# A change to a kernel

A Trainium2 kernel in Tile. Each change is traced through the code before it is run; then its result is given, and at the end why.

## The kernel

This version passes the check below. Parts that the changes do not touch are left out, as marked.

~~~python
from contextlib import ExitStack
import concourse.bass as bass
import concourse.tile as tile
from concourse import mybir
from concourse.bass import ds
from concourse.masks import make_identity
from concourse._compat import with_exitstack
F32 = mybir.dt.float32
BF16 = mybir.dt.bfloat16
I32 = mybir.dt.int32
AF = mybir.ActivationFunctionType
ALU = mybir.AluOpType
AX = mybir.AxisListType
ENG = mybir.EngineType
PSUM = bass.MemoryType.PSUM
P = 128
T = 11
U = 4
W = 64
S = 64
F = 512
D = 128
HEADS = 4
EPS = 1e-5
SLOPE = 0.2
CH = D // HEADS
# ... lines 27 to 41 left out
):
    nc = tc.nc
    N = x.shape[0]
# ... lines 45 to 47 left out
    assert E % T == 0 and E % SUP == 0 and x.shape[1] == D and H == 2 * D
    R = E // T
    NF, tail = divmod(R, P)
    sizes = [P] * NF + [tail] * (tail > 0)
    NCH = len(sizes)
    NB = -(-N // P)
    NS = -(-NB // 2)
    NA = max(N + W, NB * D)
    def grouped(most):
        made, n0 = [], 0
        while n0 < N:
            nb = min(most, (N - n0) // P)
            made.append((n0, P, nb) if nb else (n0, N - n0, 1))
            n0 += P * nb if nb else N - n0
        return made
    groups, duos = grouped(4), grouped(2)
    assert len(duos) == NS or (len(duos) == NS + 1 and duos[-2][2] == 1)
    done_at = [min(NCH, -(-(n0 + rows * nb) * NCH // N) + LATE) for n0, rows, nb in groups]
    const = ctx.enter_context(tc.tile_pool(name="const", bufs=1))
    dram = ctx.enter_context(tc.tile_pool(name="dram", bufs=1, space=bass.MemoryType.DRAM))
    edge_stack = ctx.enter_context(ExitStack())
    edge_pool = edge_stack.enter_context(tc.tile_pool(name="edges", bufs=1))
    setup = ctx.enter_context(ExitStack())
    setup_pool = setup.enter_context(tc.tile_pool(name="setup", bufs=1))
# ... lines 72 to 82 stand in the diff
    t3d = dram.tile([N + W, 2 * HEADS], F32)
    adj = dram.tile([NS, P, NB * 2 * P], BF16)
    ea_rows = edge_attr.rearrange("(r t) d -> r (t d)", t=T)
    def store(table, t, n0, rows, nb, eng=nc.sync):
        eng.dma_start(table[n0 : n0 + rows * nb].rearrange("(b p) d -> p b d", p=rows), t[:rows, :nb, :])
    def gather(to, table, index, t, K):
        nc.gpsimd.indirect_dma_start(
            out=to, out_offset=None, in_=table,
            in_offset=bass.IndirectOffsetOnAxis(ap=index[:K, t : t + 1], axis=0))
# ... lines 92 to 95 left out
    ident = const.tile([P, P], F32)
    make_identity(nc, ident)
# ... lines 98 to 103 left out
    w0i = const.tile([1, NCH], I32)
    bad = const.tile([1, 3], F32)
    slow = const.tile([1, 1], I32)
    xn = const.tile([P, NB, D], F32)
    degc = const.tile([P, 2 * NS], F32)
    def load_x(eng):
        for n0, rows, nb in groups:
            eng.dma_start(xn[:rows, n0 // P : n0 // P + nb, :],
                          x[n0 : n0 + rows * nb].rearrange("(b p) d -> p b d", p=rows))
    todo_dma = []
    def later(to, of, odd=False):
        todo_dma.append((to, of, odd))
    def flush_dma(eng):
        for to, of, odd in todo_dma:
# ... lines 118 to 123 left out
    def load(ap, shape, name, pool=const):
        t = pool.tile(shape, F32, name=name)
        later(t, ap)
        return t
# ... lines 128 to 222 left out
    def prepare_chunks(prep, pps):
# ... lines 224 to 226 left out
        ends = prep.tile([P, 2, NCH], F32, name="ends")
# ... lines 228 to 232 left out
        for k, op, res in ((0, ALU.min, w0b), (1, ALU.max, w1b)):
# ... lines 234 to 258 left out
        for (n0, rows, nb), at in zip(groups, done_at):
# ... lines 260 to 273 left out
    def transposed(pool, pps, t, rows, nb, name, G=4):
# ... lines 275 to 282 left out
    def layernorm(pool, t, to, rows, nb):
        st = pool.tile([P, 4, 6], F32, name="st")
        mv = pool.tile([P, 4, 2], F32, name="mv")
        for b in range(nb):
            nc.vector.bn_stats(st[:rows, b, :], t[:rows, b, :])
        for b in range(nb):
            nc.vector.bn_aggr(mv[:rows, b, :], st[:rows, b, :])
        yield
        rs = pool.tile([P, 4], F32, name="rs")
        nc.scalar.activation(rs[:rows, :nb], mv[:rows, :nb, 1], AF.Sqrt, bias=eps[:rows])
        yield
        nc.vector.reciprocal(rs[:rows, :nb], rs[:rows, :nb])
        for b in range(nb):
            nc.vector.tensor_scalar(to[:rows, b, :], t[:rows, b, :], mv[:rows, b, 0:1], rs[:rows, b : b + 1],
                                    op0=ALU.subtract, op1=ALU.mult)
        yield
    def update(pool, po, n0, rows, nb, plus=None, G=4):
        xb = xn[:, n0 // P : n0 // P + nb, :]
        t = pool.tile([P, G, D], F32, name="res")
        nc.vector.tensor_add(t[:rows, :nb], po[:rows, :nb], (xb if plus is None else plus)[:rows, :nb])
        yield from layernorm(pool, t, xb, rows, nb)
        return xb
# ... lines 305 to 311 left out
    def node0(agg, pool, pps, n0, rows, nb, G=4):
# ... lines 313 to 317 left out
        xb = xn[:, b0 : b0 + nb, :]
# ... lines 319 to 333 left out
        xb = yield from update(pool, po, n0, rows, nb, m, G)
# ... lines 335 to 345 left out
    def node1(acc, parts, pool, pps, n0, rows, nb):
# ... lines 347 to 356 left out
        rec = pool.tile([P, F], F32, name="rec")
# ... lines 358 to 377 left out
        xb = xn[:, b0 : b0 + nb, :]
# ... lines 379 to 387 left out
        xb = yield from update(pool, po, n0, rows, nb, m)
# ... lines 389 to 395 left out
        v = pool.tile([P, 4, D], F32, name="res")
        for b in range(nb):
            nc.vector.scalar_tensor_tensor(v[:rows, b, :], beV[:rows], degc[:rows, b0 + b : b0 + b + 1], pv[:rows, b, :],
                                           op0=ALU.mult, op1=ALU.add)
        yield
        if parts is None:
            store(t2, v, n0, rows, nb)
            vT = yield from transposed(pool, pps, v, rows, nb, "vT")
            nc.vector.tensor_copy(acc[:, 0, cols], vT[:, :n])
        else:
            to = [p[:, b0 : b0 + nb, :] for p in parts]
# ... lines 407 to 409 left out
            yield from split(to, v, v, rows, nb)
    def node2(acc, al, pool, pps, n0, rows, nb, G=4, hT=None):
# ... lines 412 to 418 left out
        nc.gpsimd.tensor_add(m[:rows, :nb], xn[:rows, b0 : b0 + nb, :], c2b[:rows].unsqueeze(1).to_broadcast([rows, nb, D]))
        yield
        po = pps.tile([P, 4, D], F32, name="na")
        for b in range(nb):
# ... lines 423 to 428 stand in the diff
            nc.tensor.matmul(ph[:rows, b, :], xT[:, b * rows : (b + 1) * rows], Wgs, start=True, stop=True)
        yield
        if keep:
            hs = acc[:, 0, n0 : n0 + nb * D].rearrange("p (b d) -> p b d", d=D)
        else:
            hs = pool.tile([P, G, HW], F32, name="hs")
        nc.scalar.copy(hs[:rows, :nb, :D], ph[:rows, :nb])
        yield
        for k in range(2):
            pr = pool.tile([P, G, D], F32, name="pr")
            nc.vector.tensor_mul(pr[:rows, :nb], hs[:rows, :nb, :D],
                                 att[:rows, k : k + 1, :].to_broadcast([rows, nb, D]))
            nc.vector.tensor_reduce(al[:rows, k, b0 : b0 + nb, :],
                                    pr[:rows, :nb].rearrange("p b (h c) -> p b h c", h=HEADS), AX.X, ALU.add)
        if keep:
            for c, of in ((slice(0, D), hs), (slice(D, HW), al[:, 0, b0 : b0 + nb, :])):
# ... lines 445 to 451 stand in the diff
        nc.vector.tensor_scalar(neg, al[:, 0], -1.0, None, op0=ALU.mult)
        lastrows = N - (NB - 1) * P
        for k, a in enumerate((al[:, 0], neg)):
            if NB > 1:
                nc.vector.tensor_reduce(ends[:, k, :], a[:, : NB - 1].rearrange("p b h -> p h b"), AX.X, ALU.max)
                nc.vector.tensor_max(ends[:lastrows, k, :], ends[:lastrows, k, :], a[:lastrows, NB - 1, :])
            else:
                nc.vector.memset(ends[:, k, :], -3.0e38)
                nc.vector.tensor_copy(ends[:lastrows, k, :], a[:lastrows, 0, :])
        pe = pps.tile([P, P], F32, name="na")
        nc.tensor.transpose(pe[: 2 * HEADS, :], ends.rearrange("p k h -> p (k h)"), ident)
        end = one.tile([2 * HEADS, 1], F32, name="end")
        nc.vector.tensor_reduce(end, pe[: 2 * HEADS, :], AX.X, ALU.max)
        pe = pps.tile([P, P], F32, name="na")
        nc.tensor.transpose(pe[:, : 2 * HEADS], end.to_broadcast([2 * HEADS, P]), ident[: 2 * HEADS, : 2 * HEADS])
        endb = one.tile([P, 2, HEADS], F32, name="endb")
        nc.vector.tensor_copy(endb.rearrange("p k h -> p (k h)"), pe[:, : 2 * HEADS])
        mid = one.tile([P, HEADS], F32, name="mid")
# ... lines 470 to 472 left out
    def shift3(acc, al, one, pool, pps):
        hn = acc[:, 2, 0 : NB * D].rearrange("p (b d) -> p b d", d=D)
        for n0, rows, nb in groups:
            nc.scalar.dma_start(hn[:rows, n0 // P : n0 // P + nb, :],
                                t3[n0 : n0 + rows * nb, 0:D].rearrange("(b p) d -> p b d", p=rows))
        endb, mid = middle(al, one, pps)
        ad = one.tile([P, NB, 2 * HEADS], F32, name="ad")
# ... lines 480 to 483 left out
        for n0, rows, nb in groups:
# ... lines 485 to 494 left out
        for n0, rows, nb in groups:
# ... lines 496 to 498 left out
            nc.vector.tensor_mul(
                m[:rows, :nb].rearrange("p b (h c) -> p b h c", h=HEADS),
                hn[:rows, b0 : b0 + nb].rearrange("p b (h c) -> p b h c", h=HEADS),
                es[:rows, b0 : b0 + nb, :].unsqueeze(3).to_broadcast([rows, nb, HEADS, D // HEADS]))
            pt = pps.tile([P, F], F32, name="na")
            for b in range(nb):
                nc.tensor.transpose(pt[:, b * rows : (b + 1) * rows], m[:rows, b, :], ident[:rows, :rows])
            nc.scalar.copy(acc[:, 1, n0 : n0 + n], pt[:, :n])
            pd = pps.tile([P, F], F32, name="na")
            for b in range(nb):
                nc.tensor.transpose(pd[:HEADS, b * rows : (b + 1) * rows], es[:rows, b0 + b, :], ident[:rows, :rows])
            nc.scalar.copy(acc[:HEADS, 0, n0 : n0 + n], pd[:HEADS, :n])
    def node3(acc, pool, pps, n0, rows, nb):
        n = rows * nb
        cols = slice(n0, n0 + n)
        rec = pool.tile([HEADS, F], F32, name="rec")
        nc.vector.reciprocal(rec[:, :n], acc[:HEADS, 0, cols])
        yield
        pr = pps.tile([P, F], F32, name="na")
        nc.tensor.matmul(pr[:, :n], sel, rec[:, :n], start=True, stop=True)
        yield
        oT = pool.tile([P, F], F32, name="oT")
        nc.vector.tensor_mul(oT[:, :n], acc[:, 1, cols], pr[:, :n])
        yield
        po = pps.tile([P, 4, D], F32, name="na")
        for b in range(nb):
            nc.tensor.transpose(po[:rows, b, :], oT[:, b * rows : (b + 1) * rows], ident)
# ... lines 526 to 532 stand in the diff
        nc.vector.tensor_mul(o[:rows, :nb], o[:rows, :nb], gb[1])
        nc.vector.tensor_add(o[:rows, :nb], o[:rows, :nb], gb[2])
# ... lines 535 to 542 stand in the diff
    def general():
        with ExitStack() as st:
            gp = st.enter_context(tc.tile_pool(name="gacc", bufs=1))
            acc = gp.tile([P, 3, NA], F32, name="gacc")
            for k in range(3):
                nc.vector.memset(acc[:, k, :], 0.0)
            load_x(nc.scalar)
            wide = gp.tile([P, F], F32, name="wide")
            nc.gpsimd.iota(wide, pattern=[[1, F]], base=0, channel_multiplier=0,
                           allow_small_or_imprecise_dtypes=True)
            src_i = gp.tile([P, NCH, T], I32, name="src_i")
            dst_i = gp.tile([P, NCH, T], I32, name="dst_i")
            chunked(src_i, src, 0)
            chunked(dst_i, dst, -1)
            row_i = gp.tile([P, NCH], I32, name="row_i")
            nc.gpsimd.iota(row_i, pattern=[[P, NCH]], base=0, channel_multiplier=1)
            nc.vector.tensor_scalar(row_i, row_i, float(R - 1), None, op0=ALU.min)
            def edges(name, rows_of):
                with tc.tile_pool(name=f"{name}s", bufs=1) as ep, \
                        tc.tile_pool(name=f"{name}sp", bufs=1, space=PSUM) as eps, \
                        tc.For_i(0, NCH, 1) as c:
                    index = ep.tile([P, T], I32, name="index")
                    nc.vector.tensor_copy(index, src_i[:, ds(c, 1), :].rearrange("p c t -> p (c t)"))
                    node = ep.tile([P, T], F32, name="node")
                    nc.vector.tensor_copy(node, dst_i[:, ds(c, 1), :].rearrange("p c t -> p (c t)"))
                    ri = ep.tile([P, 1], I32, name="ri")
                    nc.vector.tensor_copy(ri, row_i[:, ds(c, 1)])
                    sums = rows_of(ep, eps, index, node, ri)
                    for b in range(0, N, F):
# ... lines 572 to 586 left out
            def nodes(name, fn):
                with tc.tile_pool(name=f"{name}g", bufs=1) as pool, \
                        tc.tile_pool(name=f"{name}gp", bufs=2, space=PSUM) as pps:
                    for g in groups:
                        drain(fn(pool, pps, *g))
            def after0(pool, pps, n0, rows, nb):
# ... lines 593 to 596 left out
                cols = slice(n0, n0 + rows * nb)
                agg = pool.tile([P, F], F32, name="agg")
                nc.vector.tensor_copy(agg[:, : rows * nb], acc[:, 1, cols])
                nc.vector.memset(acc[:, 0:2, cols], 0.0)
                yield from node0(agg, pool, pps, n0, rows, nb)
            def rows0(ep, eps, index, node, ri):
                g = ep.tile([P, T, D], F32, name="g")
                for t in range(T):
                    gather(g[:, t, :], x, index, t, P)
                return [(0, P, [lambda t: ones, lambda t: g[:, t, :]])]
            def rows1(ep, eps, index, node, ri):
                ea = ep.tile([P, T, D], F32, name="ea")
                gather(ea.rearrange("p t d -> p (t d)"), ea_rows, ri, 0, P)
                g = ep.tile([P, T, H], F32, name="g1")
                for t in range(T):
                    gather(g[:, t, :], t1, index, t, P)
                for t in range(T):
                    pt = eps.tile([P, P], F32, name="tp")
                    nc.tensor.transpose(pt, ea[:, t, :], ident)
# ... lines 616 to 621 left out
                return [(0, P, [lambda t: g[:, t, 0:P], lambda t: g[:, t, P:H], lambda t: ea[:, t, :]])]
            def rows2(ep, eps, index, node, ri):
                g = ep.tile([P, T, D], F32, name="g")
                for t in range(T):
# ... lines 626 to 632 stand in the diff
                nc.vector.tensor_scalar(node_i, node, 0.0, None, op0=ALU.max)
                d = ep.tile([P, T, 2 * HEADS], F32, name="d3")
# ... lines 635 to 641 stand in the diff
                gh = g[:, :, :D].rearrange("p t (h c) -> p t h c", h=HEADS)
                nc.vector.tensor_mul(gh, gh, e.unsqueeze(3).to_broadcast([P, T, HEADS, D // HEADS]))
                return [(1, P, [lambda t: g[:, t, :D]]), (0, HEADS, [lambda t: e[:, t, :]])]
            edges("g0", rows0)
# ... lines 646 to 652 left out
            with tc.tile_pool(name="g3o", bufs=1) as one, tc.tile_pool(name="g3op", bufs=2, space=PSUM) as pps:
                drain(shift3(acc, al, one, one, pps))
            edges("g3", rows3)
            nodes("g3", lambda *a: node3(acc, *a))
    def fast():
        def value(c, *engines):
            return nc.values_load(w0i[0:1, c : c + 1], engines=list(engines), min_val=0, max_val=N - 1,
                                  skip_runtime_bounds_check_because="it is the least of some nodes' numbers")
        class Nodes:
            def __init__(self, fn, which, at):
                self.fn, self.left, self.now = fn, list(zip(which, at)), None
            def step(self, c, n):
                for _ in range(n):
                    if self.now is None:
                        if not self.left or self.left[0][1] > c + 1:
                            return
                        self.now = self.fn(*self.left.pop(0)[0])
# ... lines 670 to 673 left out
            def rest(self):
# ... lines 675 to 683 left out
        def onehot(ep, c, bufs=2):
            K = sizes[c]
# ... lines 686 to 694 left out
        def product(ps, parts, a, lo, hi, n):
            for k in range(lo, hi):
                b, part = divmod(k, 3)
                nc.tensor.matmul(ps[:, :n], parts[part][:, b, :], a(b)[:, :n], start=k == 0, stop=k == 3 * NB - 1)
        def dense0(stack):
            NSUP = E // SUP
            LO = 2 * NB
# ... lines 702 to 706 left out
            with tc.tile_pool(name="d0e", bufs=1) as ep:
                fi = ep.tile([1, NSUP], I32, name="fi")
                ff = ep.tile([1, NSUP], F32, name="ff")
                with nc.allow_non_contiguous_dma(reason="one element a stretch of edges"):
# ... lines 711 to 713 left out
                with tc.tile_pool(name="d0ep", bufs=1, space=PSUM) as pps:
                    pt = [pps.tile([P, F], F32, name=f"na{a}") for a in range(0, NSUP, F)]
                    for k, a in enumerate(range(0, NSUP, F)):
                        n = min(F, NSUP - a)
                        nc.tensor.matmul(pt[k][:, :n], ones[0:1, :], ff[:, a : a + n], start=True, stop=True)
                        nc.scalar.copy(firsts[:, a : a + n], pt[k][:, :n])
            with tc.tile_pool(name="d0o", bufs=1) as one, tc.tile_pool(name="d0", bufs=1) as ep, \
                    tc.tile_pool(name="d0n", bufs=1) as pool, \
                    tc.tile_pool(name="d0b", bufs=2, space=PSUM) as bps, \
# ... lines 723 to 728 stand in the diff
                    n = ep.tile([P, 2], F32, name="n1", bufs=2)
                    less = ep.tile([P, NSUP], F32, name="less")
                    for k in range(2):
                        nc.vector.tensor_scalar(less, firsts, nodes_of[:, 2 * sb + k : 2 * sb + k + 1], None,
                                                op0=ALU.is_lt, op1=ALU.add, accum_out=n[:, k : k + 1])
                    nc.vector.tensor_scalar(n, n, -1.0, 0.0, op0=ALU.add, op1=ALU.max)
                    at1[sb] = ep.tile([P, 2], I32, name="at1", bufs=3)
                    nc.vector.tensor_scalar(at1[sb], n, float(SUP), None, op0=ALU.mult)
                    sup[sb] = ep.tile([P, 2, SUP], I32, name="sup", bufs=2)
                    for k in range(2):
                        gather(sup[sb][:, k, :], dst_e, at1[sb], k, P)
                def find(sb):
                    n = ep.tile([P, 2], F32, name="n2", bufs=2)
                    less = ep.tile([P, NSUP], F32, name="less")
                    for k in range(2):
                        nc.vector.scalar_tensor_tensor(
                            less[:, :SUP], sup[sb][:, k, :], nodes_of[:, 2 * sb + k : 2 * sb + k + 1], ones[:, 0:1].to_broadcast([P, SUP]),
                            op0=ALU.is_lt, op1=ALU.mult, accum_out=n[:, k : k + 1])
                    nc.vector.tensor_add(n, n, at1[sb])
                    at2[sb] = ep.tile([P, 2], I32, name="at2", bufs=2)
                    nc.vector.tensor_scalar(at2[sb], n, float(E - S), None, op0=ALU.min)
                    slots[sb] = ep.tile([P, 2, 2, S], I32, name="slots", bufs=2)
                    for k in range(2):
                        for j, of in enumerate((dst_e, src_e)):
                            gather(slots[sb][:, k, j, :], of, at2[sb], k, P)
                    del at1[sb], sup[sb]
                def sort(sb):
                    d, s = slots[sb][:, :, 0, :], slots[sb][:, :, 1, :]
                    mine = ep.tile([P, 2, S], F32, name="mine")
# ... lines 758 to 760 left out
                    if 2 * sb + 2 > R0:
                        k0 = 2 * sb - R0 // 2 * 2
                        of = ep.tile([P, 2, S], I32, name="of")
                        nc.vector.tensor_tensor(of, s, mine, ALU.mult)
                        nc.sync.dma_start(slot_src[k0 : k0 + 2].rearrange("b p s -> p b s"), of)
                        none = ep.tile([P, 2, S], F32, name="none")
# ... lines 767 to 792 left out
                def make(g, j):
                    sb, i = divmod(g, STEPS)
                    if i == 0 and j == 0:
                        A[sb] = ep.tile([P, LO, P], BF16, name="A", bufs=2)
                    ps = bps.tile([P, 2, F], F32, name="pa")
# ... lines 798 to 805 left out
                parts = [xs[:, k] for k in range(3)]
# ... lines 807 to 837 left out
                for k in (0, 3):
                    nc.gpsimd.tensor_copy(eye[:, k, :], ident)
# ... lines 840 to 843 left out
                todo = Nodes(lambda n0, rows, nb: node0(aggs.pop(n0), pool, pps, n0, rows, nb, 2), duos,
                             [n0 // (2 * P) + 3 for n0, rows, nb in duos])
                side = [chain, prepare_weights(pps), prepare_chunks(one, pps)]
                def aside(n):
                    for _ in range(n):
                        while side and next(side[0], side) is side:
                            side.pop(0)
                for sb in range(NS + 1):
                    ps, terms = None, 3 * NB
                    if sb > 0:
                        ps = sps.tile([P, 2 * P], F32, name="sum")
                        n_sum = min(2 * P, NB * P - (sb - 1) * 2 * P)
                        a_sum = A[sb - 1].rearrange("p (l k) q -> p l (k q)", k=2)
                    for i in range(STEPS):
# ... lines 858 to 863 stand in the diff
                               (3, sort, 2), (3, turn, 2)] if sb == 0 else [
                            (0, search, sb + 4), (0, find, sb + 3), (0, sort, sb + 2), (2, turn, sb + 2)]
                        for at, fn, of in due:
                            if at == i and of < NS:
# ... lines 868 to 870 left out
                        for j in range(QN // (2 * QI)):
                            if sb < NS:
                                make(g, j)
                            if ps is not None:
                                k, of = i * (QN // (2 * QI)) + j, STEPS * (QN // (2 * QI))
                                product(ps, parts, lambda b: a_sum[:, b, :], k * terms // of, (k + 1) * terms // of, n_sum)
# ... lines 877 to 881 left out
                        ohs.pop(g, None)
                    if sb > 0:
                        for n0, rows, nb in duo(sb - 1):
                            aggs[n0] = pool.tile([P, 2 * P], F32, name="agg", bufs=2)
                            o = n0 - (sb - 1) * 2 * P
                            nc.scalar.copy(aggs[n0][:, : rows * nb], ps[:, o : o + rows * nb])
                        del A[sb - 1]
                    if sb < NS:
                        k0, k1 = 4 * sb, min(4 * sb + 4, LO)
                        own = ep.tile([P, 4, P], BF16, name="own")
                        nc.gpsimd.tensor_add(own[:, : k1 - k0], A[sb][:, k0:k1, :], eye[:, : k1 - k0])
# ... lines 893 to 898 left out
        def dense2(parts, node, left):
            most = groups[-2][0] // P if len(groups) > 2 else NB
            Q = -(-most // 4)
            cuts = [*range(Q, most, Q), most] + [NB] * (most < NB)
            hT, A, sums = {}, {}, {}
            with tc.tile_pool(name="d2", bufs=4) as ep, tc.tile_pool(name="d2n", bufs=1) as pool, \
                    tc.tile_pool(name="d2s", bufs=4, space=PSUM) as sps, \
                    tc.tile_pool(name="d2p", bufs=2, space=PSUM) as pps:
                todo = Nodes(lambda *g: node(pool, pps, *g, 2, hT.pop(g[0])), duos, [n0 // (2 * P) + 1 for n0, rows, nb in duos])
                def load(sb):
                    for a, b in zip([0] + cuts, cuts):
                        t = ep.tile([P, b - a, 2 * P], BF16, name=f"A{b - a}", bufs=6 if b <= most else 3)
                        nc.sync.dma_start(t.rearrange("p l q -> p (l q)"), adj[sb, :, a * 2 * P : b * 2 * P])
                        for k in range(a, b):
                            A[sb, k] = t[:, k - a, :]
                def add(sb, b0, b1, also):
                    if b0 == 0:
                        load(sb)
                        sums[sb] = sps.tile([P, 2 * P], F32, name="sum")
                    n = min(2 * P, NB * P - sb * 2 * P)
                    for k in range(3 * b0, 3 * b1, 10):
                        product(sums[sb], parts, lambda b: A[sb, b], k, min(k + 10, 3 * b1), n)
                        also()
                    if b1 == NB:
                        ps = sums.pop(sb)
                        for n0, rows, nb in duo(sb):
                            hT[n0] = pool.tile([P, 2 * P], F32, name="hT", bufs=5)
                            nc.scalar.activation(hT[n0][:, : rows * nb], ps[:, n0 - sb * 2 * P : n0 - sb * 2 * P + rows * nb],
                                                 AF.Relu, bias=c1c)
# ... lines 928 to 934 left out
        def mlp(name, node, pool, pps):
            AHEAD = 5
            units = [(c, a, min(U, T - a)) for c in range(NCH) for a in range(0, T, U)]
            with tc.tile_pool(name=f"{name}e", bufs=1) as ep, \
                    tc.tile_pool(name=f"{name}ep", bufs=2, space=PSUM) as eps:
# ... lines 940 to 944 left out
                def load(i):
                    c, a, k = units[i]
                    K = sizes[c]
                    ea[i] = ep.tile([P, U, D], F32, name="ea", bufs=AHEAD + 2)
                    nc.sync.dma_start(ea[i].rearrange("p t d -> p (t d)")[:K, : k * D],
                                      ea_rows[c * P : c * P + K, a * D : (a + k) * D])
                    g[i] = ep.tile([P, U, H], F32, name="g1", bufs=AHEAD + 1)
                    if a == 0:
                        load_edges(c + 6)
                    for t in range(k):
                        gather(g[i][:K, t, :], t1, edges[c][:, 0, :], a + t, K)
                def transposes(i):
                    c, a, k = units[i]
                    K = sizes[c]
# ... lines 959 to 965 left out
                def product(i):
                    c, a, k = units[i]
                    K = sizes[c]
# ... lines 969 to 977 left out
                def sums(i):
                    c, a, k = units[i]
                    K = sizes[c]
                    if a == 0:
                        seg[c] = eps.tile([P, 3 * P], F32, name="seg")
                    ps = seg[c]
# ... lines 984 to 992 left out
                    if a + k == T:
                        sg = ep.tile([P, 3 * P], F32, name="sg", bufs=2)
# ... lines 995 to 997 left out
                def fold():
                    if summed:
                        c, sg = summed.pop(0)
# ... lines 1001 to 1008 left out
                    if added[0] < done_at[0] - 1:
                        next(weights, None)
                    todo.step(added[0], 1)
                for i in range(AHEAD):
                    load(i)
                transposes(0)
                for i in range(len(units) + 1):
                    if i + AHEAD < len(units):
                        load(i + AHEAD)
                    if i + 1 < len(units):
                        transposes(i + 1)
                    if i < len(units):
                        product(i)
                    fold()
                    if i:
                        sums(i - 1)
                while summed:
                    fold()
            return todo
        def attend(acc, al):
            M = 3 * (CH + 1)
            NP = -(-NB // 2)
            hn = acc[:, 0, 0 : NB * D].rearrange("p (b h c) -> p b h c", h=HEADS, c=CH)
            flat = acc[:, 1:3, :].rearrange("p k n -> p (k n)").bitcast(BF16)
            US = (2 * NB + NB // 2) * M
            tabs = []
# ... lines 1035 to 1041 stand in the diff
                    tc.tile_pool(name="f3r", bufs=1, space=PSUM) as rps, \
                    tc.tile_pool(name="f3p", bufs=1, space=PSUM) as pps:
                endb, mid = middle(al, one, pps)
                far = one.tile([1, HEADS], F32, name="far")
# ... lines 1046 to 1049 left out
                mids = mid.unsqueeze(1).to_broadcast([P, NB, HEADS])
                us = one.tile([P, NB, HEADS, 2], F32, name="us")
                vs = one.tile([P, NB, HEADS, 2], F32, name="vs")
                t = one.tile([P, NB, HEADS], F32, name="neg")
                bias = one.tile([P, NB, HEADS], F32, name="bias")
                nc.vector.tensor_tensor(t, al[:, 0], endb[:, 0:1, :].to_broadcast([P, NB, HEADS]), ALU.min)
# ... lines 1056 to 1059 left out
                s = one.tile([P, NB, HEADS], F32, name="neg")
# ... lines 1061 to 1064 left out
                shift = one.tile([P, max(1, NB - R0), HEADS], F32, name="shift")
                es = one.tile([P, max(1, NB - R0), HEADS], F32, name="es")
                if rest:
                    nc.vector.scalar_tensor_tensor(shift, s[:, R0:], SLOPE, s[:, R0:], op0=ALU.mult, op1=ALU.max)
                    nc.vector.tensor_add(es, al[:, 0, R0:], al[:, 1, R0:])
# ... lines 1070 to 1098 left out
                def width(of):
                    return sum(rows * nb for n0, rows, nb in of)
                def targets(k, h, n0, of):
                    to = one.tile([P, 2 * F], F32, name=f"ad{k % 2}")
                    last = None
                    for m0, rows, nb in of:
# ... lines 1105 to 1107 left out
                        for j in range(nb):
                            nc.tensor.transpose(pt[:, j * rows : (j + 1) * rows],
                                                al[:rows, 1, m0 // P + j, h : h + 1].to_broadcast([rows, P]),
                                                ident[:rows, :rows])
# ... lines 1112 to 1115 left out
                def close(h, of, s):
                    sT = []
                    for (m0, rows, nb), sums in zip(of, s):
                        sT.append(ep.tile([M, 2, F], F32, name="sT"))
                        nc.scalar.copy(sT[-1][:, 0, : rows * nb], sums[0])
                    yield 1
                    for t, (m0, rows, nb), sums in zip(sT, of, s):
                        nc.vector.tensor_copy(t[:, 1, : rows * nb], sums[1])
                    yield
                    for (m0, rows, nb), t in zip(of, sT):
                        b0 = m0 // P
                        po = pps.tile([P, 4, 2, CH + 1], F32, name="na")
# ... lines 1128 to 1132 left out
                        o = pool.tile([P, 4, 2, CH + 1], F32, name="oh")
                        nc.vector.tensor_mul(o[:rows, :nb], po[:rows, :nb],
                                             vs[:rows, b0 : b0 + nb, h, :].unsqueeze(3).to_broadcast([rows, nb, 2, CH + 1]))
                        nc.vector.tensor_add(o[:rows, :nb, 0], o[:rows, :nb, 0], o[:rows, :nb, 1])
                        rec = pool.tile([P, 4], F32, name="rec")
                        nc.vector.reciprocal(rec[:rows, :nb], o[:rows, :nb, 0, CH])
                        nc.vector.tensor_mul(hn[:rows, b0 : b0 + nb, h, :], o[:rows, :nb, 0, :CH],
# ... lines 1140 to 1172 stand in the diff
                                shift[:, b - R0].unsqueeze(1).to_broadcast([P, S, HEADS]), op0=ALU.mult, op1=ALU.add)
                            own = pool.tile([P, HW], F32, name="own")
# ... lines 1175 to 1204 stand in the diff
                    def add(self, fn):
                        self.left.append(fn)
                    def step(self, now):
                        if self.left and now >= self.due:
                            lag = next(self.left[0], self)
                            if lag is self:
                                self.left.pop(0)
                            self.due = now if lag is self else now + (lag or self.lag)
                    def rest(self):
                        while self.left:
# ... lines 1215 to 1235 stand in the diff
                    tab, minus = tabs[h % 2]
                    s = [[sps.tile([P, F], F32, name="s") for g in of] for _ in range(2)]
                    ns = -(-n // (2 * P))
                    w = n // ns
                    begun = set()
                    if k + 1 < len(steps):
                        sums.add(targets(k + 1, *steps[k + 1]))
                    if n0 == 0:
                        news.rest()
                    if n0 == units[min(1, len(units) - 1)][0] and h + 1 < HEADS:
                        news.add(tables(h + 1, groups))
                    for b in range(0, NB, 2):
                        kk = min(2, NB - b)
# ... lines 1249 to 1257 stand in the diff
                        def wide(x):
                            return x[:, :kk, :n].rearrange("p l (s q) -> p s l q", q=w)
                        bt = ep.tile([P, 2, 2 * F], BF16, name="B")
                        nc.vector.tensor_tensor(wide(bt), At[:, :ns, :kk, :w], wide(r), ALU.min)
                        ct = ep.tile([P, 2 * F], BF16, name="C")
                        nc.vector.tensor_sub(ct[:, :n].rearrange("p (s q) -> p s q", q=w), At[:, :ns, 0, :w],
                                             bt[:, 0, :n].rearrange("p (s q) -> p s q", q=w))
                        terms = [(0, tab[:, b, 0], lambda c0, c1: bt[:, 0, c0:c1])]
                        if kk == 2:
                            terms += [(0, tab[:, b + 1, 0], lambda c0, c1: bt[:, 1, c0:c1]),
                                      (1, minus[:, b // 2], lambda c0, c1: bt[:, 1, c0:c1]),
                                      (1, tab[:, b + 1, 1], lambda c0, c1: At[:, c0 // w : c1 // w, 1, :w])]
                        terms.append((1, tab[:, b, 1], lambda c0, c1: ct[:, c0:c1]))
                        for j, (to, row, rhs) in enumerate(terms):
                            row = row.rearrange("p k c -> p (k c)")
                            stop = b + 2 >= NB and all(q[0] != to for q in terms[j + 1 :])
                            for g, (m0, rows, nb) in enumerate(of):
                                c0, c1 = m0 - n0, m0 - n0 + rows * nb
# ... lines 1276 to 1287 stand in the diff
        setup.close()
        with tc.tile_pool(name="facc", bufs=1) as one:
            acc = one.tile([P, 3, NA], F32, name="acc")
            for k in range(3):
                nc.vector.memset(acc[:, k, :], 0.0)
            two, third = [acc[:, k, 0 : NB * D].bitcast(BF16).rearrange("p (b k d) -> p k b d", k=2, d=D) for k in (1, 2)]
            parts = [two[:, 0], two[:, 1], third[:, 0]]
            al = one.tile([P, 2, NB, HEADS], F32, name="al")
            nc.vector.memset(al, 0.0)
            with tc.tile_pool(name="f1n", bufs=1) as pool, tc.tile_pool(name="f1np", bufs=2, space=PSUM) as pps:
                left = mlp("f1", lambda *a: node1(acc, parts, *a), pool, pps)
                dense2(parts, lambda *a: node2(acc, al, *a), left)
# ... lines 1300 to 1333 left out
~~~

## The check

Each version is built for the chip and then run in the instruction-level simulator with its race detector on. The run must end, and the outputs must be finite and agree with the reference within bounds. A version can fail by a data race, a semaphore race, a deadlock, NaN or inf, wrong values, a read of memory that it has not written, or a refusal by the build. The simulator fills memory that was never written with NaN and refuses most reads of bytes that still belong to an earlier tile. Tile gives a tile its slot at its first write; tiles of one tag take their slots in the order in which the code first writes them, while other ready work may be reordered; a deadlock over slots is found when the kernel is built.

## Change 1, to the kernel above

~~~diff
--- before.py
+++ after.py
@@ -72,11 +72,13 @@
     by_hand = ctx.enter_context(ExitStack())
     by_hand.enter_context(tc.manual_schedule())
     HW = D + HEADS
+    HP = HW + 28
     t1 = dram.tile([N, H], F32)
     t2 = dram.tile([N, D], F32)
-    t3 = dram.tile([N, HW], F32)
-    UNITS = max(1, (len(groups) - 1) // 2)
-    rest = groups[2 * UNITS :]
+    t3 = dram.tile([N, HP], F32)
+    t4 = dram.tile([N, D], F32)
+    MATRIX = max(1, 9 * len(groups) // 13)
+    rest = groups[MATRIX:]
     R0 = rest[0][0] // P if rest else NB
     slot_src = dram.tile([max(2, 2 * NS - R0 // 2 * 2), P, S], I32)
     slot_not = dram.tile([max(2, 2 * NS - R0 // 2 * 2), P, S], F32)
@@ -423,6 +425,7 @@
             nc.tensor.matmul(po[:rows, b, :], hT[:, b * rows : (b + 1) * rows], V2s, start=True, stop=True)
         yield
         xb = yield from update(pool, po, n0, rows, nb, m, G)
+        store(t4, xb, n0, rows, nb)
         xT = yield from transposed(pool, pps, xb, rows, nb, "xT", G)
         ph = pps.tile([P, 4, D], F32, name="na")
         for b in range(nb):
@@ -445,7 +448,7 @@
                 nc.sync.dma_start(t3[n0 : n0 + n, c].rearrange("(b p) d -> p b d", p=rows), of[:rows, :nb])
         else:
             nc.vector.tensor_copy(hs[:rows, :nb, D:], al[:rows, 0, b0 : b0 + nb, :])
-            store(t3, hs, n0, rows, nb)
+            store(t3[:, :HW], hs, n0, rows, nb)
     def middle(al, one, pps):
         ends = one.tile([P, 2, HEADS], F32, name="ends")
         neg = one.tile([P, NB, HEADS], F32, name="neg")
@@ -526,7 +529,9 @@
         yield
         yield from finish3(po, pool, n0, rows, nb)
     def finish3(po, pool, n0, rows, nb):
-        o = pool.tile([P, 4, D], F32, name="o")
+        was = pool.tile([P, 4, D], F32, name="was")
+        nc.sync.dma_start(was[:rows, :nb], t4[n0 : n0 + rows * nb].rearrange("(b p) d -> p b d", p=rows))
+        o = pool.tile([P, 4, D], F32, name="o", bufs=2)
         gb = [gbc[:rows, k : k + 1, :].to_broadcast([rows, nb, D]) for k in range(3)]
         nc.vector.tensor_add(o[:rows, :nb], po[:rows, :nb], gb[0])
         yield from layernorm(pool, o, o, rows, nb)
@@ -535,8 +540,10 @@
         yield
         nc.scalar.activation(o[:rows, :nb], o[:rows, :nb], AF.Relu)
         yield
-        xb = yield from update(pool, o, n0, rows, nb)
-        store(out, xb, n0, rows, nb)
+        t = pool.tile([P, 4, D], F32, name="res")
+        nc.vector.tensor_add(t[:rows, :nb], o[:rows, :nb], was[:rows, :nb])
+        yield from layernorm(pool, t, o, rows, nb)
+        store(out, o, n0, rows, nb)
     def drain(g):
         for _ in g:
             pass
@@ -626,7 +633,7 @@
                     gather(g[:, t, :], t2, index, t, P)
                 return [(0, P, [lambda t: g[:, t, :]])]
             def rows3(ep, eps, index, node, ri):
-                g = ep.tile([P, T, HW], F32, name="g3")
+                g = ep.tile([P, T, HP], F32, name="g3")
                 for t in range(T):
                     gather(g[:, t, :], t3, index, t, P)
                 node_i = ep.tile([P, T], I32, name="node_i")
@@ -635,7 +642,7 @@
                 for t in range(T):
                     gather(d[:, t, :], t3d, node_i, t, P)
                 e = ep.tile([P, T, HEADS], F32, name="e3")
-                nc.vector.tensor_add(e, g[:, :, D:], d[:, :, :HEADS])
+                nc.vector.tensor_add(e, g[:, :, D:HW], d[:, :, :HEADS])
                 nc.vector.scalar_tensor_tensor(e, e, SLOPE, e, op0=ALU.mult, op1=ALU.max)
                 nc.vector.tensor_sub(e, e, d[:, :, HEADS:])
                 nc.scalar.activation(e, e, AF.Exp)
@@ -723,6 +730,8 @@
                     tc.tile_pool(name="d0s", bufs=2, space=PSUM) as sps, \
                     tc.tile_pool(name="d0p", bufs=2, space=PSUM) as pps:
                 eye = one.tile([P, 4, P], BF16, name="eye")
+                rim = one.tile([P, HP - HW], F32, name="rim")
+                nc.gpsimd.memset(rim, 0.0)
                 dst_e, src_e = (v.rearrange("(e o) -> e o", o=1) for v in (dst, src))
                 at1, sup, at2, slots, table, made, ohs, A = {}, {}, {}, {}, {}, {}, {}, {}
                 def search(sb):
@@ -858,6 +867,10 @@
                         g = sb * STEPS + i
                         if g == 2:
                             flush_dma(nc.sync)
+                            for n0, rows, nb in ((0, P, N // P), (N // P * P, N % P, 1)):
+                                if rows and nb:
+                                    nc.sync.dma_start(t3[n0 : n0 + rows * nb, HW:].rearrange("(b p) d -> p b d", p=rows),
+                                                      rim[:rows].unsqueeze(1).to_broadcast([rows, nb, HP - HW]))
                             for c in range(6):
                                 load_edges(c)
                         due = [(1, sort, 1), (1, turn, 1), (2, find, 2), (2, search, 3), (3, find, 3), (3, search, 4),
@@ -1035,7 +1048,7 @@
             for k in range(2):
                 of = flat[:, k * US : (k + 1) * US].rearrange("p (n k c) -> p n k c", k=3, c=CH + 1)
                 tabs.append((of[:, : 2 * NB].rearrange("p (b s) k c -> p b s k c", s=2), of[:, 2 * NB :]))
-            units = [(groups[2 * k][0], groups[2 * k : 2 * k + 2]) for k in range(UNITS)]
+            units = [(groups[k][0], groups[k : min(k + 2, MATRIX)]) for k in range(0, MATRIX, 2)]
             with tc.tile_pool(name="f3c", bufs=1) as one, tc.tile_pool(name="f3", bufs=2) as ep, \
                     tc.tile_pool(name="f3n", bufs=1) as pool, \
                     tc.tile_pool(name="f3s", bufs=6, space=PSUM) as sps, \
@@ -1140,33 +1153,49 @@
                                              rec[:rows, :nb].unsqueeze(2).to_broadcast([rows, nb, CH]))
                         if h == HEADS - 1:
                             ends.add(finish3(hn[:, b0 : b0 + nb].rearrange("p b h c -> p b (h c)"), pool, m0, rows, nb))
+                Q, BEFORE = 8, 3
+                chunks = [(g, j, q) for g, (n0, rows, nb) in enumerate(rest) for j in range(nb) for q in range(0, S, Q)]
+                rows_of, slots = {}, {}
+                def issue(i):
+                    if i < len(chunks):
+                        g, j, q = chunks[i]
+                        if q == 0:
+                            k = rest[g][0] // P + j - R0 // 2 * 2
+                            slots[g, j] = [ep.tile([P, S], dt, name=name) for dt, name in ((I32, "slot"), (F32, "none"))]
+                            for t, of in zip(slots[g, j], (slot_src, slot_not)):
+                                nc.sync.dma_start(t, of[k])
+                        rows_of[i] = ep.tile([P, Q, HP], F32, name="g3", bufs=BEFORE + 1)
+                        for t in range(Q):
+                            gather(rows_of[i][:, t, :], t3, slots[g, j][0], q + t, P)
                 def gathered():
-                    Q = 8
-                    chunks = [(g, j, q) for g, (n0, rows, nb) in enumerate(rest) for j in range(nb) for q in range(0, S, Q)]
-                    rows_of, slots = {}, {}
-                    def issue(i):
-                        if i < len(chunks):
-                            g, j, q = chunks[i]
-                            if q == 0:
-                                k = rest[g][0] // P + j - R0 // 2 * 2
-                                slots[g, j] = [ep.tile([P, S], dt, name=name) for dt, name in ((I32, "slot"), (F32, "none"))]
-                                for t, of in zip(slots[g, j], (slot_src, slot_not)):
-                                    nc.sync.dma_start(t, of[k])
-                            rows_of[i] = ep.tile([P, Q, HW], F32, name="g3", bufs=4)
-                            for t in range(Q):
-                                gather(rows_of[i][:, t, :], t3, slots[g, j][0], q + t, P)
-                    for i in range(3):
-                        issue(i)
-                    yield 8
+                    ps = go = None
+                    def add(i):
+                        x, q = rows_of.pop(i), chunks[i][2]
+                        for t in range(Q):
+                            nc.tensor.matmul(ps, ident, x[:, t, :HW], start=False, stop=q + t == S - 1)
+                    def end(i):
+                        nonlocal go
+                        g, j, q = chunks[i]
+                        if q + Q == S:
+                            n0, rows, nb = rest[g]
+                            if j == 0:
+                                go = pool.tile([P, 4, D], F32, name="go")
+                            rec = pool.tile([P, HEADS], F32, name="rec3")
+                            nc.vector.reciprocal(rec[:rows], ps[:rows, D:])
+                            nc.vector.tensor_mul(go[:rows, j].rearrange("p (h c) -> p h c", h=HEADS),
+                                                 ps[:rows, :D].rearrange("p (h c) -> p h c", h=HEADS),
+                                                 rec[:rows].unsqueeze(2).to_broadcast([rows, HEADS, CH]))
+                            if j == nb - 1:
+                                ends.add(finish3(go, pool, n0, rows, nb))
                     for i, (g, j, q) in enumerate(chunks):
-                        issue(i + 3)
                         n0, rows, nb = rest[g]
                         b = n0 // P + j
-                        x = rows_of.pop(i)
-                        e = x[:, :, D:]
+                        if i:
+                            add(i - 1)
+                        issue(i + BEFORE)
+                        x = rows_of[i]
+                        e = x[:, :, D:HW]
                         if q == 0:
-                            if j == 0:
-                                go = pool.tile([P, 4, D], F32, name="go")
                             less = pool.tile([P, S, HEADS], F32, name="less")
                             nc.vector.scalar_tensor_tensor(
                                 less, slots[g, j][1].unsqueeze(2).to_broadcast([P, S, HEADS]), 300.0,
@@ -1175,30 +1204,24 @@
                             nc.vector.tensor_mul(own[:, :D].rearrange("p (h c) -> p h c", h=HEADS), hn[:, b],
                                                  es[:, b - R0].unsqueeze(2).to_broadcast([P, HEADS, CH]))
                             nc.vector.tensor_copy(own[:, D:], es[:, b - R0])
-                            ps = rps.tile([P, HW], F32, name="sg")
-                            nc.tensor.matmul(ps, ident, own, start=True, stop=False)
-                            yield
                         nc.vector.tensor_add(e, e, al[:, 1, b].unsqueeze(1).to_broadcast([P, Q, HEADS]))
                         nc.vector.scalar_tensor_tensor(e, e, SLOPE, e, op0=ALU.mult, op1=ALU.max)
                         nc.vector.tensor_sub(e, e, less[:, q : q + Q])
                         yield
+                        if i:
+                            end(i - 1)
                         nc.scalar.activation(e, e, AF.Exp)
                         yield
+                        if q == 0:
+                            ps = rps.tile([P, HW], F32, name="sg")
+                            nc.tensor.matmul(ps, ident, own, start=True, stop=False)
                         xh = x[:, :, :D].rearrange("p t (h c) -> p t h c", h=HEADS)
                         nc.vector.tensor_mul(xh, xh, e.unsqueeze(3).to_broadcast([P, Q, HEADS, CH]))
                         yield
-                        for t in range(Q):
-                            nc.tensor.matmul(ps, ident, x[:, t, :], start=False, stop=q + t == S - 1)
+                    if chunks:
+                        add(len(chunks) - 1)
                         yield
-                        if q + Q == S:
-                            rec = pool.tile([P, HEADS], F32, name="rec3")
-                            nc.vector.reciprocal(rec[:rows], ps[:rows, D:])
-                            nc.vector.tensor_mul(go[:rows, j].rearrange("p (h c) -> p h c", h=HEADS),
-                                                 ps[:rows, :D].rearrange("p (h c) -> p h c", h=HEADS),
-                                                 rec[:rows].unsqueeze(2).to_broadcast([rows, HEADS, CH]))
-                            if j == nb - 1:
-                                ends.add(finish3(go, pool, n0, rows, nb))
-                            yield
+                        end(len(chunks) - 1)
                 class Lane:
                     def __init__(self, lag=2):
                         self.left, self.due, self.lag = [], 0, lag
@@ -1215,21 +1238,29 @@
                             self.step(self.due)
                 A, ready = {}, {}
                 steps = [(h, *u) for h in range(HEADS) for u in units]
-                work = [(n0, of, a) for h, n0, of in steps for a in range(0, NB, 2)]
+                LB = 4
+                room = xn.rearrange("p b d -> p (b d)").bitcast(BF16)
+                assert 3 * 4 * LB * 2 * P <= 2 * NB * D
+                work = [(n0, of, a) for h, n0, of in steps for a in range(0, NB, LB)]
                 def load(i):
                     if i < len(work):
                         n0, of, a = work[i]
-                        n, sb = min(2, NB - a), n0 // (2 * P)
-                        A[i] = ep.tile([P, 4, 2, 2 * P], BF16, name="A", bufs=4)
+                        n, sb = min(LB, NB - a), n0 // (2 * P)
+                        ring = slice(i % 3 * 4 * LB * 2 * P, (i % 3 + 1) * 4 * LB * 2 * P)
+                        A[i] = room[:, ring].rearrange("p (k l q) -> p k l q", k=4, l=LB)
                         for k in range(-(-width(of) // (2 * P))):
                             nc.sync.dma_start(A[i][:, k, :n].rearrange("p l q -> p (l q)"),
                                               adj[sb + k, :, a * 2 * P : (a + n) * 2 * P])
-                sums, news, ends, others = Lane(), Lane(), Lane(), Lane(1)
-                for i in range(3):
+                sums, news, ends = Lane(), Lane(), Lane()
+                for i in range(2):
                     load(i)
+                for i in range(BEFORE):
+                    issue(i)
                 drain(targets(0, *steps[0]))
                 first = [tables(0, groups[k::2], True) for k in range(2)]
-                others.add(gathered())
+                slotted, taken, gone = gathered(), 0, 0
+                parts = 3 * len(chunks)
+                every = (NB * sum(width(of) for h, n0, of in steps) - 8 * 4 * F) / max(1, parts)
                 made, i, now = 0, 0, 0
                 for k, (h, n0, of) in enumerate(steps):
                     ad, n = ready.pop(k), width(of)
@@ -1249,9 +1280,13 @@
                         while k == 0 and made < 4 * min(len(groups) + 1, b // 8 * 2 + 4):
                             next(first[made % 2], None)
                             made += 1
-                        load(i + 3)
-                        At = A.pop(i)
-                        i += 1
+                        l0 = b % LB
+                        if l0 == 0:
+                            load(i + 2)
+                            i += 1
+                        At = A[i - 1][:, :, l0 : l0 + kk]
+                        if b + kk == min(NB, b - l0 + LB):
+                            del A[i - 1]
                         r = ep.tile([P, 2, 2 * F], BF16, name="r")
                         for l in range(kk):
                             nc.scalar.activation(r[:, l, :n], ad[:, :n], AF.Relu, bias=bias[:, b + l, h : h + 1], scale=BIG)
@@ -1276,12 +1311,17 @@
                                 nc.tensor.matmul(s[to][g][:M, : c1 - c0], row, rhs(c0, c1), start=to not in begun, stop=stop)
                             begun.add(to)
                         now += 1
-                        for lane in (sums, news, ends, others):
+                        for lane in (sums, news, ends):
                             lane.step(now)
+                        gone += n * kk
+                        while taken < parts and gone - 8 * 4 * F >= taken * every:
+                            next(slotted, None)
+                            taken += 1
                     sums.rest()
                     sums.add(close(h, of, [[s[to][g][:M, : of[g][1] * of[g][2]] for to in range(2)] for g in range(len(of))]))
                     sums.due = now + 2
-                for lane in (others, sums, news, ends):
+                drain(slotted)
+                for lane in (sums, news, ends):
                     lane.rest()
         with ExitStack() as stack:
             dense0(stack)
~~~

### Trace

1. Hunks in order.
- Setup: HP = 132 + 28 = 160. `t3` widens to [N, HP], `t4` [N, D] is new, and `MATRIX` replaces `UNITS`, moving `rest` and `R0`.
- `node2`: `store(t4, xb, ...)`, and the t3 store becomes `t3[:, :HW]`.
- `finish3`: new tag `was`, `o` with bufs=2, residual read from `t4` instead of `xn`.
- `rows3`: g is HP wide, and `e` reads `D:HW`.
- `dense0`: `rim` is memset and copied by DMA to `t3[:, HW:]`.
- `attend`: units may end in a single group. `issue`/`gathered` are re-pipelined over tags g3, slot, none, go, less, own and sg.
- Ring: `A` tiles become views of `xn` (`room`), LB = 4. The `others` lane becomes paced `next(slotted)`.

2. Setup sizes. N is not printed. With 13 groups, MATRIX = 9, R0 = 36, and units = groups [0:2], [2:4], [4:6], [6:8], [8:9]. A single unit has n = 512, ns = 2, w = 256; a double has n = 1024, ns = 4, w = 256. `s` takes 2 or 4 of 6 `sps` buffers. PSUM in `attend` is 6 + 1 + 1 = 8 banks, as before.

3. Is any column of t3 read unwritten? A gather now takes 160 columns. `node2` writes 0:132. The two rim entries cover (0, P, N // P) and the remainder, so every row gets columns 132:160. `nc.gpsimd.memset(rim, 0.0)` precedes the DMA in the code, and both touch tile `rim`, so Tile orders them. The source has a zero step, which the Trainium skill's DMA page allows for a source; the destination names each element once. The last dim is 28 contiguous floats, so at most about (128/16) x NB descriptors per engine, far below 65,535. Closed for `fast`.

4. Does `general` read those columns unwritten? `rows3` gathers HP columns and `general` has no rim write. The call sites of `general` are in left-out lines, so whether `dense0` precedes it cannot be shown. `w0i`, `bad` and `slow` sit beside `prepare_chunks`, which is run from `dense0`, and that is consistent with the rim being written first. The arithmetic uses only `:D` and `D:HW`. It stays a small open risk.

5. t4: written by `store(t4, xb, ...)` after `update`, over duos in `fast` and groups in `general`; each covers all N rows. `finish3` reads `t4[n0 : n0 + rows * nb]` into `was` with the same block layout. Both are accesses to a DRAM tile, so the read waits for the completion of the writes. `was` is read only at `[:rows, :nb]`. Closed.

6. `room`: 3 * 4 * 4 * 256 = 12288 bf16 elements against 2 * NB * 128. The assert needs NB >= 48. Thirteen groups with twelve full ones give NB >= 49: 12544 elements. Would a smaller N fail the assert? Yes, but N is not printed, while the 9/13 ratio and ring size agree with NB near 49.

7. Live data under the ring: who still reads `xn` when `load(0)` writes it? The nearest earlier reads are the t4 store, the transposes in `node2` and `c2b` adds. All are traced before `attend`, on the same tile, so Tile gives the DMA its waits. Later, `finish3` no longer calls `update`, so `xn` is not read as features. `general` refills it with `load_x`.

8. Ring rotation. Initially `load(0)` and `load(1)` fill slots 0 and 1. At b = 0, `load(2)` fills slot 2, i = 1, and `At = A[0][:, :, 0:2]`. At b = 2, l0 = 2, At is l 2:4, 4 == min(49, 4), and A[0] is deleted. At b = 4, `load(3)` rewrites slot 0; all readers of work 0 (`bt`, `ct`, the matmul on At) were already traced, and the overlap is visible in `xn`. Middle: work i reads slot i % 3 and load(i+2) writes (i-1) % 3. Last: b = 48, l0 = 0, kk = 1, n = 1, 49 == 49 deletes it. There are 13 works per step and 13 increments. Only k < ns and l < n are read, exactly what the DMA wrote.

9. Gather pipeline, tag g3, 4 buffers. `issue(0..2)` come first. At i = 0: `issue(3)`, live 0 to 3. At i = 1: `add(0)` reads chunk 0 and pops it, then `issue(4)` takes its slot after PE's reads. Last: `issue` past len does nothing and `add(len-1)` follows. Slot tags have 2 buffers: block 1's are written at i = 5, block 2's at i = 13, when block 0's gathers and `less` are long traced.

10. PSUM `sg`, one buffer. At i = 8 (q == 0 of block 1): `add(7)` ends block 0 with stop=True, then after a yield `end(7)` reads `ps[:rows]`, and only later `ps = rps.tile` is followed by the start=True matmul. The reads precede reallocation, so the start=True matmul cannot overwrite block 0 before it is read. `own` and `less` are rewritten only after their earlier readers are traced.

11. Tag `go`, one buffer: can a new `go` be written before the queued `finish3` has traced its read? That would be a slot cycle. Weight: every = (49 * 18432 - 16384) / 312, about 2842 with rest blocks 4+4+4+1, so 0.72 parts per `now` on double units. Groups 1 and 2 end while `ends` is empty. Group 3 ends near part 289 in the last head, about 15 steps into unit 2. Ahead of it are four finishers of 9 steps at lag 2. With unit 1 starting at 0, they run from about 8 to 80. The tail's `go` is written by `end(len-1)`, which sits after the extra yield: 3*104 + 1 pieces against 312 nexts, hence in `drain(slotted)`, after step 100. The queued finisher's first step reads `go` near 80. Closed for these numbers, with some 20 steps to spare; another N would need its own count.

12. `finish3` tags: `ends` runs one generator at a time, so `was`, `res`, `st` and `mv` with one buffer rotate in order; `store(out, o)` reads `o` before its slot returns. In `attend` the operands are F32 SBUF on VectorE, legal.

13. Space in `attend`: `A` frees 4 x 4096 = 16384 bytes; g3 adds 4 x 896 = 3584; `was` and second `o` add 4096. Net lower. `rim` adds 112 bytes in `dense0`. In `general` the growth is a few KiB against an unprintable total.

14. Values: `e`, `less`, `own` and the sums keep their formulas; `add` multiplies `x[:, t, :HW]` after exp and the product of that chunk. The residual is the same h as `xn` held. `gathered` is drained before `ends.rest()`, so the tail is stored.

15. Weighing: no printed line yields a fault. The riskiest new access is the ring in `xn`, closed by `load(i + 2)` standing after every traced reader of slot (i - 1) % 3, with `finish3` reading `t4`. Remaining doubt lies in hidden N (assert, `go` margin) and the place of `general`. The forecast is a pass.

Verdict before the run: it passes the check (chance of passing: 77 in 100).

### Result

The version passed the check.

## Why change 1 passed

A near version produced NaN or inf:

~~~text
NonfiniteError: t3_70 has 3584 nan elements, 17.5% of the runs that the gather moves
~~~

From that version to this one:

~~~diff
--- before.py
+++ after.py
@@ -731,4 +731,6 @@
                     tc.tile_pool(name="d0p", bufs=2, space=PSUM) as pps:
                 eye = one.tile([P, 4, P], BF16, name="eye")
+                rim = one.tile([P, HP - HW], F32, name="rim")
+                nc.gpsimd.memset(rim, 0.0)
                 dst_e, src_e = (v.rearrange("(e o) -> e o", o=1) for v in (dst, src))
                 at1, sup, at2, slots, table, made, ohs, A = {}, {}, {}, {}, {}, {}, {}, {}
@@ -866,4 +868,8 @@
                         if g == 2:
                             flush_dma(nc.sync)
+                            for n0, rows, nb in ((0, P, N // P), (N // P * P, N % P, 1)):
+                                if rows and nb:
+                                    nc.sync.dma_start(t3[n0 : n0 + rows * nb, HW:].rearrange("(b p) d -> p b d", p=rows),
+                                                      rim[:rows].unsqueeze(1).to_broadcast([rows, nb, HP - HW]))
                             for c in range(6):
                                 load_edges(c)
~~~

The change widens the row that each gather of `t3` moves to HP = 160 floats, while `node2` still fills only HW = 132 of them (`store(t3[:, :HW], ...)` or the keep path's two column slices). The easiest break is therefore columns 132 to 159. The lines that hold are `nc.gpsimd.memset(rim, 0.0)` and the DMA to `t3[n0 : n0 + rows * nb, HW:]` at `g == 2`. Its entries `(0, P, N // P)` and `(N // P * P, N % P, 1)` cover all N rows, and `dense0` stands before `attend` in the code, so Tile orders the write before the gathers.

The near version lacks exactly these lines. Its message gives 3584 NaN elements and 17.5%: 128 rows times 28 columns is 3584, and 28/160 is 17.5%, which is one gather of 128 rows with only the added columns unwritten.

The deciding rule comes from the stated check and the message: memory never written holds NaN, and every element a gather moves counts, even though the printed arithmetic reads only `:D`, `D:HW` or `:HW`. On that arithmetic the near version's garbage would stay out of the result on a chip (not run).

The trace in hindsight. The forecast was right. Step 3 decided it. Step 11 is false at "about 15 steps into unit 2": with its own NB = 49, part 289 needs gone near 837,800. The last head starts at 677,376 and a double unit adds 50,176, so three units are complete and the point is about 5 steps into unit 3, counted from 0. From the step's origin that is 55, beside the close of unit 2, due from 52. Its two finishers may queue ahead, depending on left-out lines in `close`, so "some 20 steps to spare" is unproven. The pass settles the `go` order and the `room` assert for the tested shape. Steps 2, 6, 8 and 11 rest on a guessed NB or group count. Step 4 rests on left-out calls and stays open unless the check ran `general`.

To carry over. When a gathered DRAM row is padded wider than its stores, check that the added columns of every row are written before the first gather, even if no arithmetic reads them, and check this on each path that gathers.
